# First version of a two-layer GNN kernel: edge MLPs in split float32r, indirect row gathers, one-hot windowed segment sums and layer norms, pipelined over five engines with hand-written semaphores

A Trainium2 kernel in raw Bass, reviewed for correctness before it was run.

## The reference

~~~python
import numpy as np
import jax
import jax.numpy as jnp
def _softmax(x, axis=-1):
    return jax.nn.softmax(x, axis=axis)
def _gelu(x):
    return jax.nn.gelu(x, approximate=True)
def _silu(x):
    return jax.nn.silu(x)
def _sigmoid(x):
    return jax.nn.sigmoid(x)
def _layernorm(x, axis=-1, eps=1e-05):
    m = jnp.mean(x, axis=axis, keepdims=True)
    v = jnp.var(x, axis=axis, keepdims=True)
    return (x - m) / jnp.sqrt(v + eps)
def _scatter_add(tgt, idx, src, axis=0):
    return tgt.at[idx].add(src)
def _segment_sum(src, seg, n):
    return jax.ops.segment_sum(src, seg, n)
kernel_name = 'mk_gnn_resnorm_d2_gnn_r32_7a5b5e'
def setup_inputs(seed: int=0):
    np.random.seed(seed)
    _w = jnp.asarray
    def _rec_inputs():
        import jax
        import jax.numpy as jnp
        _gk = jax.random.key(seed)
        x = -8.776e-05 + 1 * jax.random.normal(jax.random.fold_in(_gk, 1), (625, 256), jnp.float32)
        _s = jax.random.randint(jax.random.fold_in(_gk, 2), (10000,), 0, 625, jnp.int32)
        _d = jax.random.randint(jax.random.fold_in(_gk, 3), (10000,), 0, 625, jnp.int32)
        _loop = jnp.arange(625, dtype=jnp.int32)
        src = jnp.concatenate([_s, _d, _loop])
        dst = jnp.concatenate([_d, _s, _loop])
        _o = jnp.argsort(dst, stable=True)
        src = src[_o]
        dst = dst[_o]
        edge_attr_256 = -8.513e-05 + 0.999844 * jax.random.normal(jax.random.fold_in(_gk, 12), (20625, 256), jnp.float32)
        edge_attr_64 = 0.000312547 + 1.00004 * jax.random.normal(jax.random.fold_in(_gk, 13), (20625, 64), jnp.float32)
        return (x, src, dst, edge_attr_256, edge_attr_64)
    x, src, dst, edge_attr_256, edge_attr_64 = _rec_inputs()
    def _L0_gnn_setup():
        import jax, jax.numpy as jnp
        import numpy as np
        N_NODES = 625
        N_EDGES = 10000
        IN_F = 256
        OUT_F = 256
        EDGE_F = 256
        def _mlp2(x, W1, b1, W2, b2):
            return jax.nn.relu(x @ W1 + b1) @ W2 + b2
        key = jax.random.key(seed)
        ks = jax.random.split(key, 12)
        def lin(k, fan_in, shape):
            bound = 1.0 / np.sqrt(fan_in)
            return jax.random.uniform(k, shape, jnp.float32, -bound, bound)
        node_feat = jax.random.normal(ks[0], (N_NODES, IN_F), jnp.float32)
        edge_feat = jax.random.normal(ks[1], (N_EDGES, EDGE_F), jnp.float32)
        src = jax.random.randint(ks[2], (N_EDGES,), 0, N_NODES, jnp.int32)
        dst = jax.random.randint(ks[3], (N_EDGES,), 0, N_NODES, jnp.int32)
        We1 = lin(ks[4], EDGE_F, (EDGE_F, 2 * EDGE_F))
        be1 = lin(ks[5], EDGE_F, (2 * EDGE_F,))
        We2 = lin(ks[6], 2 * EDGE_F, (2 * EDGE_F, IN_F))
        be2 = lin(ks[7], 2 * EDGE_F, (IN_F,))
        Wn1 = lin(ks[8], IN_F, (IN_F, 2 * IN_F))
        bn1 = lin(ks[9], IN_F, (2 * IN_F,))
        Wn2 = lin(ks[10], 2 * IN_F, (2 * IN_F, OUT_F))
        bn2 = lin(ks[11], 2 * IN_F, (OUT_F,))
        eps = jnp.zeros((1,), jnp.float32)
        return {'node_feat': node_feat, 'edge_feat': edge_feat, 'src': src, 'dst': dst, 'We1': We1, 'be1': be1, 'We2': We2, 'be2': be2, 'Wn1': Wn1, 'bn1': bn1, 'Wn2': Wn2, 'bn2': bn2, 'eps': eps}
    _L0_gnn_all = _L0_gnn_setup()
    _L0_gnn_in = {k: v for k, v in _L0_gnn_all.items() if k in ('We1', 'be1', 'We2', 'be2', 'Wn1', 'bn1', 'Wn2', 'bn2', 'eps')}
    del _L0_gnn_all
    def _L1_gnn_setup():
        import jax, jax.numpy as jnp
        import numpy as np
        N, E, H, DE = (10000, 250000, 256, 64)
        EPS = 1e-05
        def _lin_init(k, fan_in, shape):
            s = 1.0 / np.sqrt(fan_in)
            return jax.random.uniform(k, shape, jnp.float32, -s, s)
        key = jax.random.key(seed)
        ks = jax.random.split(key, 12)
        x = jax.random.normal(ks[0], (N, H), jnp.float32)
        edge_index = jax.random.randint(ks[1], (2, E), 0, N)
        edge_attr = jax.random.normal(ks[2], (E, DE), jnp.float32)
        d_in = H + DE
        W1 = _lin_init(ks[3], d_in, (d_in, H))
        b1 = _lin_init(ks[4], d_in, (H,))
        W2 = _lin_init(ks[5], H, (H, H))
        b2 = _lin_init(ks[6], H, (H,))
        Wg = _lin_init(ks[7], d_in, (d_in, H))
        bg = _lin_init(ks[8], d_in, (H,))
        gamma = jnp.ones((H,), jnp.float32)
        beta = jnp.zeros((H,), jnp.float32)
        return {'x': x, 'edge_index': edge_index, 'edge_attr': edge_attr, 'W1': W1, 'b1': b1, 'W2': W2, 'b2': b2, 'Wg': Wg, 'bg': bg, 'gamma': gamma, 'beta': beta}
    _L1_gnn_all = _L1_gnn_setup()
    _L1_gnn_in = {k: v for k, v in _L1_gnn_all.items() if k in ('W1', 'b1', 'W2', 'b2', 'Wg', 'bg', 'gamma', 'beta')}
    del _L1_gnn_all
    return {'x': x, 'src': src, 'dst': dst, 'edge_attr_256': edge_attr_256, 'edge_attr_64': edge_attr_64, 'L0_gnn_We1': _L0_gnn_in['We1'], 'L0_gnn_be1': _L0_gnn_in['be1'], 'L0_gnn_We2': _L0_gnn_in['We2'], 'L0_gnn_be2': _L0_gnn_in['be2'], 'L0_gnn_Wn1': _L0_gnn_in['Wn1'], 'L0_gnn_bn1': _L0_gnn_in['bn1'], 'L0_gnn_Wn2': _L0_gnn_in['Wn2'], 'L0_gnn_bn2': _L0_gnn_in['bn2'], 'L0_gnn_eps': _L0_gnn_in['eps'], 'L1_gnn_W1': _L1_gnn_in['W1'], 'L1_gnn_b1': _L1_gnn_in['b1'], 'L1_gnn_W2': _L1_gnn_in['W2'], 'L1_gnn_b2': _L1_gnn_in['b2'], 'L1_gnn_Wg': _L1_gnn_in['Wg'], 'L1_gnn_bg': _L1_gnn_in['bg'], 'L1_gnn_gamma': _L1_gnn_in['gamma'], 'L1_gnn_beta': _L1_gnn_in['beta']}
def reference(x, src, dst, edge_attr_256, edge_attr_64, L0_gnn_We1, L0_gnn_be1, L0_gnn_We2, L0_gnn_be2, L0_gnn_Wn1, L0_gnn_bn1, L0_gnn_Wn2, L0_gnn_bn2, L0_gnn_eps, L1_gnn_W1, L1_gnn_b1, L1_gnn_W2, L1_gnn_b2, L1_gnn_Wg, L1_gnn_bg, L1_gnn_gamma, L1_gnn_beta):
    import jax
    import jax.numpy as jnp
    def _L0_gnn_ref(node_feat, edge_feat, src, dst, We1, be1, We2, be2, Wn1, bn1, Wn2, bn2, eps):
        import jax, jax.numpy as jnp
        import numpy as np
        N_NODES = 625
        N_EDGES = 10000
        IN_F = 256
        OUT_F = 256
        EDGE_F = 256
        def _mlp2(x, W1, b1, W2, b2):
            return jax.nn.relu(x @ W1 + b1) @ W2 + b2
        e = _mlp2(edge_feat, We1, be1, We2, be2)
        msg = jax.nn.relu(node_feat[src] + e)
        out_h = jax.ops.segment_sum(msg, dst, num_segments=N_NODES)
        out = _mlp2((1.0 + eps[0]) * node_feat + out_h, Wn1, bn1, Wn2, bn2)
        return out
    def _L1_gnn_ref(x, edge_index, edge_attr, W1, b1, W2, b2, Wg, bg, gamma, beta):
        import jax, jax.numpy as jnp
        import numpy as np
        N, E, H, DE = (10000, 250000, 256, 64)
        EPS = 1e-05
        def _lin_init(k, fan_in, shape):
            s = 1.0 / np.sqrt(fan_in)
            return jax.random.uniform(k, shape, jnp.float32, -s, s)
        src, dst = (edge_index[0], edge_index[1])
        ei = jnp.concatenate([x[src], edge_attr], axis=-1)
        core = jnp.maximum(ei @ W1 + b1, 0.0) @ W2 + b2
        gate = jax.nn.sigmoid(ei @ Wg + bg)
        msg = gate * core
        agg = jax.ops.segment_sum(msg, dst, num_segments=x.shape[0])
        out = agg + x
        mu = jnp.mean(out, axis=-1, keepdims=True)
        var = jnp.var(out, axis=-1, keepdims=True)
        out = (out - mu) * jax.lax.rsqrt(var + EPS) * gamma + beta
        return out
    edge_index = jnp.stack([src, dst])
    x = _layernorm(x + _L0_gnn_ref(x, edge_attr_256, src, dst, L0_gnn_We1, L0_gnn_be1, L0_gnn_We2, L0_gnn_be2, L0_gnn_Wn1, L0_gnn_bn1, L0_gnn_Wn2, L0_gnn_bn2, L0_gnn_eps), axis=-1)
    x = _layernorm(x + _L1_gnn_ref(x, edge_index, edge_attr_64, L1_gnn_W1, L1_gnn_b1, L1_gnn_W2, L1_gnn_b2, L1_gnn_Wg, L1_gnn_bg, L1_gnn_gamma, L1_gnn_beta), axis=-1)
    return x
_drawn_inputs = setup_inputs
def setup_inputs(seed=0):
    import zlib
    import numpy as np
    out = dict(_drawn_inputs(seed))
    spreads = {'L1_gnn_gamma': (1.0, 0.2), 'L1_gnn_beta': (0.0, 0.1)}
    factors = {'L0_gnn_be1': 5.742, 'L0_gnn_bn1': 8.0, 'L0_gnn_bn2': 8.0, 'L1_gnn_bg': 6.117}
    for name, (base, spread) in spreads.items():
        noise = np.random.default_rng([zlib.crc32(name.encode()), seed]).standard_normal(out[name].shape)
        drawn = base * np.exp(spread * noise) if base else spread * noise
        out[name] = jnp.asarray(drawn.astype(out[name].dtype))
    for name, factor in factors.items():
        out[name] = (out[name] * factor).astype(out[name].dtype)
    return out
~~~

## The kernel

A first version; none has passed the check yet.

The kernel runs both message-passing layers over 41 blocks of 512 destination-sorted edges. Each fp32 operand of the edge MLPs is split into a float32r high and low part, so that several matmul passes recover nearly fp32 accuracy. Source rows are gathered by indirect DMA through a double-buffered index slot. Messages are summed into a 64-node window by one-hot matmuls, with a general path if a block spans more nodes. Five peeled steps fill the pipeline, an engine loop covers the pairs of blocks after them, and node MLPs and norms run between and after the edge phases.

~~~python
from contextlib import ExitStack
import concourse.bass as bass
from concourse import mybir
F32 = mybir.dt.float32
F32R = mybir.dt.float32r
I32 = mybir.dt.int32
U32 = mybir.dt.uint32
ALU = mybir.AluOpType
ACT = mybir.ActivationFunctionType
AX = mybir.AxisListType
P = 128
NODES = 625
NT = 5
NP = NODES // NT
NHALF = (320, 305)
EDGES = 20625
BLK = 512
TPB = BLK // P
NBLK = -(-EDGES // BLK)
TILES = NBLK * TPB
FULL_TILES = EDGES // P
TAIL = EDGES - FULL_TILES * P
D = 256
KD = D // P
HID = 512
KH = HID // P
DE = 64
WIN = 64
NWIN = -(-NODES // WIN)
ACC = NODES + WIN - 1
LN_EPS = 1e-5
PAD_DST = -100000
LAG = 5
PAIRS = (NBLK - LAG) // 2
assert LAG + 2 * PAIRS == NBLK and 2 * DE == P
def run_steps(eng, step, last, first=0, pairs=PAIRS):
    for b in range(first, LAG):
        step(b, b // 2, b % 2)
    with eng.Fori(0, pairs) as i:
        step(2 * i + LAG, i + LAG // 2, LAG % 2)
        step(2 * i + LAG + 1, i + (LAG + 1) // 2, (LAG + 1) % 2)
    for b in range(LAG + 2 * pairs, last + 1):
        step(b, b // 2, b % 2)
def at_least(b, k):
    return b >= k if isinstance(b, int) else True
def inside(b):
    return 0 <= b < NBLK if isinstance(b, int) else True
def gnn_two_layers(nc, x, xT, src, dst, dst_first, efT, eaT, We1, be1, We2, be2, Wn1, bn1, Wn2, bn2, eps,
                   W1, b1, W2, b2, Wg, bg, gamma, beta, out):
    with ExitStack() as ctx:
        def sb(name, shape, dt=F32):
            return ctx.enter_context(nc.sbuf_tensor(name, shape, dt))
        def sem(name):
            return ctx.enter_context(nc.semaphore(name))
        def two(name):
            return [sem(name + "0"), sem(name + "1")]
        xtab = nc.dram_tensor("xtab", [NODES, D], F32, kind="Internal").ap()
        ptab = nc.dram_tensor("ptab", [NODES, 2 * D], F32, kind="Internal").ap()
        we1_raw = sb("we1_raw", [P, KD, HID])
        we1 = [sb(f"we1_{n}", [P, KD, HID], F32R) for n in "hl"]
        we2 = [sb(f"we2_{n}", [P, KH, D], F32R) for n in "hl"]
        we2_raw = sb("we2_raw", [P, KH, D])
        w2_raw = sb("w2_raw", [P, KD, D])
        w2 = [sb(f"w2_{n}", [P, KD, D], F32R) for n in "hl"]
        wp_raw = sb("wp_raw", [P, 2 * D])
        wp_hi = sb("wp_hi", [P, 2 * D], F32R)
        wp = sb("wp", [P, 2 * D], F32R)
        wx = sb("wx", [P, KD, 2 * D])
        wn1 = sb("wn1", [P, KD, HID])
        wn2 = sb("wn2", [P, KH, D])
        b2pad_raw = sb("b2pad_raw", [P, D])
        b2hi = sb("b2hi", [P, D], F32R)
        b2lo = sb("b2lo", [P, D], F32R)
        ones_r = sb("ones_r", [P, P], F32R)
        be1c = sb("be1c", [P, KH])
        bn1c = sb("bn1c", [P, KH])
        be2b = sb("be2b", [P, D])
        bn2r = sb("bn2r", [1, D])
        bpr = sb("bpr", [1, 2 * D])
        ones1 = sb("ones1", [1, P])
        ones_f = sb("ones_f", [P, P])
        gamma_b = sb("gamma_b", [P, D])
        beta_b = sb("beta_b", [P, D])
        epsp1 = sb("epsp1", [P, 1])
        ident = sb("ident", [P, P])
        xn = sb("xn", [NP, NT, D])
        acc = sb("acc", [P, KD, ACC])
        hT = sb("hT", [P, KD, NODES])
        yn = sb("yn", [NP, NT, D])
        xb2 = yn
        x1 = sb("x1", [NP, NT, D])
        stats = sb("stats", [NP, NT, 6])
        mv = sb("mv", [NP, NT, 2])
        sd = sb("sd", [NP, NT])
        rstd = sb("rstd", [NP, NT])
        src_all = sb("src_all", [P, TILES], I32)
        src_slot = sb("src_slot", [P, 2, TPB], I32)
        dst_i = sb("dst_i", [P, TILES], I32)
        dst_f = sb("dst_f", [P, TILES])
        dst_r = sb("dst_r", [P, TILES])
        first_i = sb("first_i", [1, NBLK], I32)
        first_f = sb("first_f", [1, NBLK])
        clamp = sb("clamp", [P, TILES])
        off = sb("off", [P, 1])
        off_i = sb("off_i", [1, 1], I32)
        iota = sb("iota", [P, NWIN * WIN])
        raw = sb("raw", [P, 2, KD, BLK])
        xh = sb("xh", [P, 2, KD, BLK], F32R)
        xl = sb("xl", [P, 2, KD, BLK], F32R)
        hf = sb("hf", [P, 2, BLK])
        hh = sb("hh", [P, 2, KH, BLK], F32R)
        hl = sb("hl", [P, 2, KH, BLK], F32R)
        xg = sb("xg", [P, 2, TPB, 2 * D])
        mf_gate = sb("mf_gate", [P, 2, 2, TPB, D])
        mf = mf_gate[:, 0, :, :, :]
        gate = mf_gate[:, 1, :, :, :]
        mh = sb("mh", [P, 2, TPB, D], F32R)
        ml = sb("ml", [P, 2, TPB, D], F32R)
        r1T = xg[:, :, :, :].rearrange("p a t d -> p (a t d)")[:, 0:KH * NODES].rearrange("p (k n) -> p k n", k=KH)
        pt = mf_gate[0:NP, :, :, :, :].rearrange("p g a t d -> p (g a t d)")[:, 0:NT * 2 * D].rearrange("p (t d) -> p t d", t=NT)
        onehot = sb("onehot", [P, 2, TPB, WIN], F32R)
        bank = [ctx.enter_context(nc.psum_tensor(f"bank{i}", [P, 512], F32)) for i in range(8)]
        s_we1, s_we2, s_w2, s_wp = sem("s_we1"), sem("s_we2"), sem("s_w2"), sem("s_wp")
        s_b2, s_small, s_x, s_idx, s_src, s_nodew = sem("s_b2"), sem("s_small"), sem("s_x"), sem("s_idx"), sem("s_src"), sem("s_nodew")
        s_xtab, s_ptab, s_out = sem("s_xtab"), sem("s_ptab"), sem("s_out")
        pool_const, dve_const = sem("pool_const"), sem("dve_const")
        hi_w, lo_w = sem("hi_w"), sem("lo_w")
        xb2_ready, prep, base_ps, off_ps, flag_ready = sem("xb2_ready"), sem("prep"), sem("base_ps"), sem("off_ps"), sem("flag_ready")
        L = [{n: sem(f"{n}_l{k}") for n in
              ("hi_done", "lo_done", "h_mm", "h_evac", "hl_done", "z_mm", "m_done", "mh_done", "ml_done",
               "slot_done", "oh_done", "sc_mm", "acc_done", "u_mm", "hg_done", "t_mm", "rh_done", "rl_done",
               "gate_done", "sc_seen", "all_summed")} for k in range(2)]
        loaded = [two("loaded_l0_"), two("loaded_l1_")]
        gathered = [two("gathered_l0_"), two("gathered_l1_")]
        acc_zero, h0_ready, n1_mm, r1_done, n2_mm, y_done, ln, sq, x1_done = (sem(n) for n in (
            "acc_zero", "h0_ready", "n1_mm", "r1_done", "n2_mm", "y_done", "ln", "sq", "x1_done"))
        lnstep = sem("lnstep")
        xt_mm, xt_done, p_mm, p_done, fin_mm, fin_done, res_done = (sem(n) for n in (
            "xt_mm", "xt_done", "p_mm", "p_done", "fin_mm", "fin_done", "res_done"))
        block = ctx.enter_context(nc.Block())
        def rows(w, n):
            return w.rearrange("(k p) n -> p k n", p=P)
        @block.sync
        def _(sp):
            def load0(b, half, q):
                if at_least(b, 2):
                    sp.wait_ge(L[0]["lo_done"], b - 1)
                sp.dma_start(raw[:, q, :, :], efT[:, :, bass.ds(b * BLK, BLK)]).then_inc(loaded[0][q], 16)
            def load1(b, half, q):
                if at_least(b, 2):
                    sp.wait_ge(L[1]["lo_done"], b - 1)
                else:
                    sp.wait_ge(L[0]["lo_done"], NBLK)
                sp.dma_start(raw[0:DE, q, 0, :], eaT[:, bass.ds(b * BLK, BLK)]).then_inc(loaded[1][q], 16)
                sp.dma_start(raw[DE:P, q, 0, :], eaT[:, bass.ds(b * BLK, BLK)]).then_inc(loaded[1][q], 16)
            sp.dma_start(we1_raw[:, :, :], rows(We1, HID)).then_inc(s_we1, 16)
            load0(0, 0, 0)
            sp.dma_start(xn[:, :, :], x.rearrange("(t p) d -> p t d", p=NP)).then_inc(s_x, 16)
            sp.dma_start(be2b[:, :], be2.partition_broadcast(P)).then_inc(s_x, 16)
            sp.dma_start(dst_i[:, :], dst).then_inc(s_idx, 16)
            sp.dma_start(first_i[:, :], dst_first).then_inc(s_idx, 16)
            sp.dma_start(src_all[:, :], src).then_inc(s_src, 16)
            sp.dma_start(we2_raw[:, :, :], rows(We2, D)).then_inc(s_we2, 16)
            load0(1, 0, 1)
            sp.wait_ge(xb2_ready, NT)
            sp.dma_start(xtab.rearrange("(t p) d -> p t d", p=NP), xb2[:, :, :]).then_inc(s_xtab, 16)
            sp.dma_start(w2_raw[:, :, :], rows(W2, D)).then_inc(s_w2, 16)
            for h in range(2):
                for g, w in enumerate((W1, Wg)):
                    sp.dma_start(wp_raw[h * DE:(h + 1) * DE, g * D:(g + 1) * D], w[D:D + DE, :]).then_inc(s_wp, 16)
            sp.wait_ge(pool_const, 2)
            sp.dma_start(b2pad_raw[0:1, :], b2).then_inc(s_b2, 16)
            for g, w in enumerate((W1, Wg)):
                sp.dma_start(wx[:, :, g * D:(g + 1) * D], rows(w[0:D, :], D)).then_inc(s_nodew, 16)
            sp.dma_start(wn1[:, :, :], rows(Wn1, HID)).then_inc(s_nodew, 16)
            sp.dma_start(wn2[:, :, :], rows(Wn2, D)).then_inc(s_nodew, 16)
            sp.dma_start(hT[:, :, :], rows(xT, NODES)).then_inc(s_nodew, 16)
            sp.dma_start(bn2r[:, :], bn2).then_inc(s_nodew, 16)
            sp.dma_start(bpr[:, 0:D], b1).then_inc(s_nodew, 16)
            sp.dma_start(bpr[:, D:2 * D], bg).then_inc(s_nodew, 16)
            sp.dma_start(gamma_b[:, :], gamma.partition_broadcast(P)).then_inc(s_nodew, 16)
            sp.dma_start(beta_b[:, :], beta.partition_broadcast(P)).then_inc(s_nodew, 16)
            run_steps(sp, load0, NBLK - 1, first=2)
            load1(0, 0, 0)
            load1(1, 0, 1)
            sp.wait_ge(p_done, NT)
            sp.dma_start(ptab.rearrange("(t p) d -> p t d", p=NP), pt[:, :, :]).then_inc(s_ptab, 16)
            run_steps(sp, load1, NBLK - 1, first=2)
            sp.wait_ge(res_done, NT)
            sp.dma_start(out.rearrange("(t p) d -> p t d", p=NP), yn[:, :, :]).then_inc(s_out, 16)
            sp.wait_ge(s_out, 16)
        @block.gpsimd
        def _(pool):
            nc.gpsimd.iota(iota[:, :], [[1, NWIN * WIN]], base=0, channel_multiplier=0,
                           allow_small_or_imprecise_dtypes=True).then_inc(pool_const, 1)
            nc.gpsimd.memset(b2pad_raw[:, :], 0.0).then_inc(pool_const, 1)
            nc.gpsimd.memset(ident[:, :], 0.0).then_inc(pool_const, 1)
            pool.wait_ge(pool_const, 3)
            nc.gpsimd.affine_select(out=ident[:, :], in_=ident[:, :], compare_op=ALU.not_equal, fill=1.0, base=0,
                                    pattern=[[-1, P]], channel_multiplier=1).then_inc(pool_const, 1)
            def slots(k, b, q):
                nc.gpsimd.tensor_copy(src_slot[:, q, :], src_all[:, bass.ds(b * TPB, TPB)]).then_inc(L[k]["slot_done"], 1)
            def gather(k, b, half, q, table, width):
                if at_least(b, 1):
                    pool.wait_ge(gathered[k][1 - q], 64 * (half + (q == 1)))
                if at_least(b, 2):
                    pool.wait_ge(L[k]["m_done" if k == 0 else "t_mm"], (b - 1) * (2 if k == 0 else 1))
                    if k == 1:
                        pool.wait_ge(L[k]["gate_done"], b - 1)
                pool.wait_ge(L[k]["slot_done"], b + 1)
                if not isinstance(b, int) or b + 1 < NBLK:
                    slots(k, b + 1, 1 - q)
                else:
                    slots(k, 0, 1 - q)
                for t in range(TPB):
                    nc.gpsimd.indirect_dma_start(
                        xg[:, q, t, 0:width], None, table,
                        bass.IndirectOffsetOnAxis(ap=src_slot[:, q, t:t + 1].bitcast(U32), axis=0),
                    ).then_inc(gathered[k][q], 16)
            def lo(k, b, q, n):
                pool.wait_ge(L[k]["hi_done"], b + 1)
                if at_least(b, 2):
                    pool.wait_ge(L[k]["h_mm" if k == 0 else "u_mm"], (b - 1) * TPB)
                elif k == 1:
                    pool.wait_ge(L[0]["h_mm"], NBLK * KH)
                nc.gpsimd.tensor_tensor(xl[:, q, 0:n, :], raw[:, q, 0:n, :], xh[:, q, 0:n, :].bitcast(F32),
                                        ALU.subtract).then_inc(L[k]["lo_done"], 1)
            def step0(b, half, q):
                if inside(b):
                    gather(0, b, half, q, xtab, D)
                if inside(b + 1) if isinstance(b, int) else True:
                    lo(0, b + 1, 1 - q, KD)
            pool.wait_ge(s_src, 16)
            slots(0, 0, 0)
            pool.wait_ge(s_xtab, 16)
            lo(0, 0, 0, KD)
            for b in range(LAG):
                step0(b, b // 2, b % 2)
            with pool.Fori(0, PAIRS - 1) as i:
                step0(2 * i + LAG, i + 1, 1)
                step0(2 * i + LAG + 1, i + 2, 0)
            step0(NBLK - 2, (NBLK - 2) // 2, 1)
            step0(NBLK - 1, (NBLK - 1) // 2, 0)
            def step1(b, half, q):
                gather(1, b, half, q, ptab, 2 * D)
                if not isinstance(b, int) or inside(b + 1):
                    lo(1, b + 1, 1 - q, 1)
            pool.wait_ge(gathered[0][0], 64 * ((NBLK + 1) // 2))
            pool.wait_ge(L[0]["slot_done"], NBLK + 1)
            slots(1, 0, 0)
            lo(1, 0, 0, 1)
            pool.wait_ge(L[0]["m_done"], 2 * NBLK)
            pool.wait_ge(s_ptab, 16)
            run_steps(pool, step1, NBLK - 1, pairs=PAIRS - 1)
        @block.scalar
        def _(act):
            act.dma_start(be1c[:, :], be1).then_inc(s_small, 16)
            act.dma_start(bn1c[:, :], bn1).then_inc(s_small, 16)
            act.dma_start(epsp1[:, :], eps.partition_broadcast(P)).then_inc(s_small, 16)
            def hi(k, b, half, q, n):
                act.wait_ge(loaded[k][q], (16 if k == 0 else 32) * (half + 1))
                if at_least(b, 2):
                    act.wait_ge(L[k]["h_mm" if k == 0 else "u_mm"], (b - 1) * TPB)
                    act.wait_ge(L[k]["lo_done"], b - 1)
                elif k == 1:
                    act.wait_ge(L[0]["h_mm"], NBLK * KH)
                nc.scalar.activation(xh[:, q, 0:n, :], raw[:, q, 0:n, :], ACT.Copy).then_inc(L[k]["hi_done"], 1)
            act.wait_ge(s_we1, 16)
            nc.scalar.activation(we1[0][:, :, :], we1_raw[:, :, :],
                                 ACT.Copy).then_inc(hi_w, 1)
            hi(0, 0, 0, 0, KD)
            act.wait_ge(s_we2, 16)
            nc.scalar.activation(we2[0][:, :, :], we2_raw[:, :, :], ACT.Copy).then_inc(hi_w, 1)
            act.wait_ge(s_small, 48)
            def h_chunk(b, q, m):
                n = TPB * b + m
                act.wait_ge(L[0]["h_mm"], n + 1)
                if at_least(b, 2):
                    act.wait_ge(L[0]["z_mm"], 2 * (b - 1))
                nc.scalar.activation(hh[:, q, m, :], bank[m][:, :], ACT.Relu, bias=be1c[:, m:m + 1])
                if m >= 2 or at_least(b, 1):
                    act.wait_ge(L[0]["hl_done"], n - 1)
                nc.scalar.activation(hf[:, m % 2, :], bank[m][:, :], ACT.Relu, bias=be1c[:, m:m + 1]).then_inc(L[0]["h_evac"], 1)
            def mh0(b, q):
                for c in range(2):
                    act.wait_ge(L[0]["m_done"], 2 * b + c + 1)
                    if at_least(b, 2):
                        act.wait_ge(L[0]["sc_seen"], b - 1)
                    nc.scalar.activation(mh[:, q, 2 * c:2 * c + 2, :], mf[:, q, 2 * c:2 * c + 2, :], ACT.Relu).then_inc(L[0]["mh_done"], 1)
            def step0(b, half, q):
                if inside(b):
                    h_chunk(b, q, 0)
                if not isinstance(b, int) or b + 1 < NBLK:
                    hi(0, b + 1, half + (q == 1), 1 - q, KD)
                if inside(b):
                    for m in range(1, KH):
                        h_chunk(b, q, m)
                if inside(b - 1):
                    mh0(b - 1, 1 - q)
            run_steps(act, step0, NBLK + 0, pairs=PAIRS - 1)
            act.wait_ge(s_w2, 16)
            nc.scalar.activation(w2[0][:, :, :], w2_raw[:, :, :], ACT.Copy).then_inc(hi_w, 1)
            act.wait_ge(s_wp, 64)
            nc.scalar.activation(wp_hi[:, :], wp_raw[:, :], ACT.Copy).then_inc(hi_w, 1)
            act.wait_ge(s_b2, 16)
            nc.scalar.activation(b2hi[:, :], b2pad_raw[:, :], ACT.Copy).then_inc(hi_w, 1)
            hi(1, 0, 0, 0, 1)
            for m in range(KH):
                act.wait_ge(n1_mm, m + 1)
                nc.scalar.activation(r1T[:, m, 0:NHALF[0]], bank[2 * (m % 2)][:, 0:NHALF[0]], ACT.Relu, bias=bn1c[:, m:m + 1]).then_inc(r1_done, 1)
                nc.scalar.activation(r1T[:, m, NHALF[0]:NODES], bank[2 * (m % 2) + 1][:, 0:NHALF[1]], ACT.Relu, bias=bn1c[:, m:m + 1]).then_inc(r1_done, 1)
            def roots(k):
                act.wait_ge(ln, k)
                nc.scalar.activation(sd[:, :], mv[:, :, 1], ACT.Sqrt).then_inc(sq, 1)
            roots(1)
            def gates(b, half, q):
                act.wait_ge(L[1]["hg_done"], TPB * (b + 1))
                if at_least(b, 2):
                    act.wait_ge(L[1]["m_done"], 2 * (b - 1))
                nc.scalar.activation(gate[:, q, :, :], xg[:, q, :, D:2 * D], ACT.Sigmoid).then_inc(L[1]["gate_done"], 1)
            def rh(b, q):
                for k in range(KD):
                    act.wait_ge(L[1]["t_mm"], b + 1)
                    if at_least(b, 2):
                        act.wait_ge(L[1]["z_mm"], 2 * (b - 1))
                    nc.scalar.activation(hh[:, q, k, :], bank[2 + k][:, :], ACT.Relu).then_inc(L[1]["rh_done"], 1)
            def mh1(b, q):
                for c in range(2):
                    act.wait_ge(L[1]["m_done"], 2 * b + c + 1)
                    if at_least(b, 2):
                        act.wait_ge(L[1]["sc_seen"], b - 1)
                    nc.scalar.activation(mh[:, q, 2 * c:2 * c + 2, :], mf[:, q, 2 * c:2 * c + 2, :], ACT.Copy).then_inc(L[1]["mh_done"], 1)
            def step1(b, half, q):
                if not isinstance(b, int) or b + 1 < NBLK:
                    hi(1, b + 1, half + (q == 1), 1 - q, 1)
                if inside(b - 1):
                    gates(b - 1, half, 1 - q)
                if inside(b - 2):
                    mh1(b - 2, q)
                if inside(b - 1):
                    rh(b - 1, 1 - q)
            run_steps(act, step1, NBLK + 1, pairs=PAIRS - 1)
            roots(2)
            roots(3)
        @block.tensor
        def _(pe):
            pe.wait_ge(prep, 2)
            nc.tensor.matmul(bank[6][:, 0:NBLK], ones1[0:1, :], first_f[0:1, :], start=True, stop=True).then_inc(base_ps, 1)
            pe.wait_ge(prep, 8)
            nc.tensor.matmul(bank[7][:, 0:1], ones_f[:, :], off[:, :], start=True, stop=True).then_inc(off_ps, 1)
            pe.wait_ge(flag_ready, 1)
            outside = pe.value_load(off_i[0:1, 0:1], min_val=0, max_val=1)
            def scatter(k, b, q, gen):
                S = L[k]
                pe.wait_ge(S["mh_done"], 2 * b + 2)
                pe.wait_ge(S["ml_done"], 2 * b + 2)
                for w in range(NWIN if gen else 1):
                    n = NWIN * b + w if gen else b
                    u = w % 2 if gen else q
                    pe.wait_ge(S["oh_done"], n + 1)
                    if at_least(b, 2) or w >= 2 or (gen and at_least(b, 1)):
                        pe.wait_ge(S["acc_done"], n - 1)
                    for f in range(KD):
                        for t in range(TPB):
                            for part, m in enumerate((mh, ml)):
                                mm = nc.tensor.matmul(bank[6 + u][:, f * WIN:(f + 1) * WIN], m[:, q, t, f * P:(f + 1) * P],
                                                      onehot[:, u, t, :], start=(t == 0 and part == 0),
                                                      stop=(t == TPB - 1 and part == 1))
                    mm.then_inc(S["sc_mm"], 1)
            def h_mm(b, q):
                pe.wait_ge(L[0]["hi_done"], b + 1)
                pe.wait_ge(L[0]["lo_done"], b + 1)
                for m in range(KH):
                    if at_least(b, 1):
                        pe.wait_ge(L[0]["h_evac"], TPB * (b - 1) + m + 1)
                    passes = [(k, w, v) for k in range(KD) for w, v in ((0, xh), (0, xl), (1, xh))]
                    for n, (k, w, v) in enumerate(passes):
                        mm = nc.tensor.matmul(bank[m][:, :], we1[w][:, k, m * P:(m + 1) * P], v[:, q, k, :],
                                              start=(n == 0), stop=(n == len(passes) - 1))
                    mm.then_inc(L[0]["h_mm"], 1)
            def z_mm(b, q):
                pe.wait_ge(L[0]["hl_done"], TPB * (b + 1))
                for c in range(2):
                    if at_least(b, 1):
                        pe.wait_ge(L[0]["m_done"], 2 * (b - 1) + c + 1)
                    for t in (2 * c, 2 * c + 1):
                        passes = [(k, w, v) for k in range(KH) for v, w in ((hh, 0), (hh, 1), (hl, 0))]
                        for n, (k, w, v) in enumerate(passes):
                            mm = nc.tensor.matmul(bank[4 + c][:, (t % 2) * D:(t % 2 + 1) * D], v[:, q, k, t * P:(t + 1) * P],
                                                  we2[w][:, k, :], start=(n == 0), stop=(n == len(passes) - 1))
                    mm.then_inc(L[0]["z_mm"], 1)
            def layer0(gen):
                def step(b, half, q):
                    if inside(b):
                        h_mm(b, q)
                    if inside(b - 1):
                        z_mm(b - 1, 1 - q)
                    if inside(b - 2):
                        scatter(0, b - 2, q, gen)
                run_steps(pe, step, NBLK + 1)
            pe.wait_ge(hi_w, 2)
            pe.wait_ge(lo_w, 2)
            pe.wait_ge(off_ps, 1)
            with pe.If(outside < 1):
                layer0(False)
            with pe.Else():
                layer0(True)
            pe.wait_ge(s_nodew, 16 * 10)
            pe.wait_ge(h0_ready, 1)
            starts = (0, NHALF[0])
            for m in range(KH):
                if m >= 2:
                    pe.wait_ge(r1_done, 2 * (m - 1))
                for c in range(2):
                    for k in range(KD):
                        mm = nc.tensor.matmul(bank[2 * (m % 2) + c][:, 0:NHALF[c]], wn1[:, k, m * P:(m + 1) * P],
                                              hT[:, k, starts[c]:starts[c] + NHALF[c]], start=(k == 0), stop=(k == KD - 1))
                mm.then_inc(n1_mm, 1)
            pe.wait_ge(r1_done, 2 * KH)
            for t in range(NT):
                if t >= 2:
                    pe.wait_ge(y_done, t - 1)
                nc.tensor.matmul(bank[4 + t % 2][0:NP, 0:D], ones1[0:1, 0:NP], bn2r[:, :], start=True, stop=False)
                for k in range(KH):
                    mm = nc.tensor.matmul(bank[4 + t % 2][0:NP, 0:D], r1T[:, k, t * NP:(t + 1) * NP], wn2[:, k, :],
                                          start=False, stop=(k == KH - 1))
                mm.then_inc(n2_mm, 1)
            for t in range(NT):
                pe.wait_ge(x1_done, t + 1)
                if t >= 2:
                    pe.wait_ge(xt_done, t - 1)
                for k in range(KD):
                    mm = nc.tensor.transpose(bank[t % 2][:, k * P:k * P + NP], x1[:, t, k * P:(k + 1) * P], ident[0:NP, 0:NP])
                mm.then_inc(xt_mm, 1)
            for t in range(NT):
                pe.wait_ge(xt_done, t + 1)
                if t >= 2:
                    pe.wait_ge(p_done, t - 1)
                nc.tensor.matmul(bank[2 + t % 2][0:NP, :], ones1[0:1, 0:NP], bpr[:, :], start=True, stop=False)
                for k in range(KD):
                    mm = nc.tensor.matmul(bank[2 + t % 2][0:NP, :], hT[:, k, t * NP:(t + 1) * NP], wx[:, k, :],
                                          start=False, stop=(k == KD - 1))
                mm.then_inc(p_mm, 1)
            def u_tile(b, q, t):
                if t == 0:
                    pe.wait_ge(L[1]["hi_done"], b + 1)
                    pe.wait_ge(L[1]["lo_done"], b + 1)
                if t >= 2 or at_least(b, 1):
                    pe.wait_ge(L[1]["hg_done"], TPB * b + t - 1)
                for n, v in enumerate((xh, xl)):
                    mm = nc.tensor.matmul(bank[t % 2][:, :], v[:, q, 0, t * P:(t + 1) * P], wp[:, :], start=(n == 0), stop=(n == 1))
                mm.then_inc(L[1]["u_mm"], 1)
            def c_tile(b, q, t):
                c = t // 2
                if t == 0:
                    pe.wait_ge(L[1]["rl_done"], KD * (b + 1))
                if t % 2 == 0 and at_least(b, 1):
                    pe.wait_ge(L[1]["m_done"], 2 * (b - 1) + c + 1)
                passes = [(ones_r[:, :], b2hi[:, :]), (ones_r[:, :], b2lo[:, :])]
                passes += [(v[:, q, k, t * P:(t + 1) * P], w2[w][:, k, :]) for k in range(KD) for v, w in ((hh, 0), (hh, 1), (hl, 0))]
                for n, (lhs, rhs) in enumerate(passes):
                    mm = nc.tensor.matmul(bank[4 + c][:, (t % 2) * D:(t % 2 + 1) * D], lhs, rhs, start=(n == 0), stop=(n == len(passes) - 1))
                if t % 2:
                    mm.then_inc(L[1]["z_mm"], 1)
            def t_mm(b, q):
                pe.wait_ge(L[1]["hg_done"], TPB * (b + 1))
                if at_least(b, 1):
                    pe.wait_ge(L[1]["rl_done"], KD * b)
                for k in range(KD):
                    for t in range(TPB):
                        mm = nc.tensor.transpose(bank[2 + k][:, t * P:(t + 1) * P], xg[:, q, t, k * P:(k + 1) * P], ident[:, :])
                mm.then_inc(L[1]["t_mm"], 1)
            def layer1(gen):
                def step(b, half, q):
                    for t in range(TPB):
                        if inside(b):
                            u_tile(b, q, t)
                        if inside(b - 2):
                            c_tile(b - 2, q, t)
                    if inside(b - 1):
                        t_mm(b - 1, 1 - q)
                    if inside(b - 3):
                        scatter(1, b - 3, 1 - q, gen)
                run_steps(pe, step, NBLK + 2)
            pe.wait_ge(hi_w, 5)
            pe.wait_ge(lo_w, 5)
            with pe.If(outside < 1):
                layer1(False)
            with pe.Else():
                layer1(True)
            pe.wait_ge(L[1]["all_summed"], 1)
            for t in range(NT):
                if t >= 2:
                    pe.wait_ge(fin_done, t - 1)
                for k in range(KD):
                    mm = nc.tensor.transpose(bank[t % 2][0:NP, k * P:(k + 1) * P], acc[:, k, t * NP:(t + 1) * NP], ident[:, :])
                mm.then_inc(fin_mm, 1)
        @block.vector
        def _(dve):
            nprep = [0]
            def p_step(ins):
                nprep[0] += 1
                ins.then_inc(prep, 1)
                dve.wait_ge(prep, nprep[0])
            p_step(nc.vector.memset(ones1[:, :], 1.0))
            dve.wait_ge(s_idx, 32)
            p_step(nc.vector.tensor_copy(first_f[:, :], first_i[:, :]))
            nc.vector.memset(ones_f[:, :], 1.0)
            dve.wait_ge(s_x, 32)
            for t in range(NT):
                nc.vector.tensor_tensor(xb2[:, t, :], xn[:, t, :], be2b[0:NP, :], ALU.add).then_inc(xb2_ready, 1)
            p_step(nc.vector.tensor_copy(dst_f[:, :], dst_i[:, :]))
            dve.wait_ge(base_ps, 1)
            p_step(nc.vector.tensor_tensor(dst_r[:, :].rearrange("p (b t) -> p b t", t=TPB),
                                           dst_f[:, :].rearrange("p (b t) -> p b t", t=TPB),
                                           bank[6][:, 0:NBLK].rearrange("p (b o) -> p b o", o=1).broadcast_to([P, NBLK, TPB]), ALU.subtract))
            p_step(nc.vector.tensor_scalar(clamp[:, :], dst_r[:, :], 0.0, float(WIN - 1), ALU.max, ALU.min))
            p_step(nc.vector.tensor_tensor(clamp[:, :], clamp[:, :], dst_r[:, :], ALU.not_equal))
            p_step(nc.vector.tensor_reduce(off[:, :], clamp[:, 0:FULL_TILES], AX.X, ALU.add))
            p_step(nc.vector.tensor_tensor(off[0:TAIL, :], off[0:TAIL, :], clamp[0:TAIL, FULL_TILES:FULL_TILES + 1], ALU.add))
            dve.wait_ge(off_ps, 1)
            nc.vector.tensor_scalar(off_i[:, :], bank[7][0:1, 0:1], 1.0, None, ALU.min).then_inc(flag_ready, 1)
            dve.wait_ge(hi_w, 1)
            nc.vector.tensor_tensor(we1[1][:, :, :], we1_raw[:, :, :],
                                    we1[0][:, :, :].bitcast(F32), ALU.subtract).then_inc(lo_w, 1)
            dve.wait_ge(hi_w, 2)
            nc.vector.tensor_tensor(we2[1][:, :, :], we2_raw[:, :, :], we2[0][:, :, :].bitcast(F32), ALU.subtract).then_inc(lo_w, 1)
            nc.vector.memset(acc[:, :, :], 0.0).then_inc(acc_zero, 1)
            dve.wait_ge(flag_ready, 1)
            outside = dve.value_load(off_i[0:1, 0:1], min_val=0, max_val=1)
            def one_hot(k, b, q, gen, w=0):
                S = L[k]
                n = NWIN * b + w if gen else b
                u = w % 2 if gen else q
                if at_least(b, 2) or w >= 2 or (gen and at_least(b, 1)):
                    dve.wait_ge(S["sc_mm"], n - 1)
                which = dst_f if gen else dst_r
                nc.vector.tensor_tensor(
                    onehot[:, u, :, :],
                    iota[:, w * WIN:(w + 1) * WIN].rearrange("p (o w) -> p o w", o=1).broadcast_to([P, TPB, WIN]),
                    which[:, bass.ds(b * TPB, TPB)].rearrange("p (t o) -> p t o", o=1).broadcast_to([P, TPB, WIN]),
                    ALU.is_equal).then_inc(S["oh_done"], 1)
            def add_window(k, b, q, gen, w=0):
                S = L[k]
                n = NWIN * b + w if gen else b
                u = w % 2 if gen else q
                dve.wait_ge(S["sc_mm"], n + 1)
                if w >= 1 or at_least(b, 1):
                    dve.wait_ge(S["acc_done"], n)
                else:
                    dve.wait_ge(acc_zero, k + 1)
                first = w * WIN if gen else dve.value_load(first_i[0:1, bass.ds(b, 1)], min_val=0, max_val=NODES - 1)
                width = min(WIN, ACC - w * WIN) if gen else WIN
                where = acc[:, :, first:first + width] if gen else acc[:, :, bass.ds(first, WIN)]
                nc.vector.tensor_tensor(
                    where, where, bank[6 + u][:, 0:KD * WIN].rearrange("p (f w) -> p f w", f=KD)[:, :, 0:width],
                    ALU.add).then_inc(S["acc_done"], 1)
            def scatter(k, b, q, gen):
                if gen:
                    for w in range(NWIN):
                        one_hot(k, b, q, gen, w)
                        add_window(k, b, q, gen, w)
                else:
                    add_window(k, b, q, gen)
                dve.wait_ge(L[k]["acc_done"], (NWIN * (b + 1)) if gen else b + 1)
                nc.vector.memset(off[:, :], 0.0).then_inc(L[k]["sc_seen"], 1)
            def hl_chunk(b, q, m):
                n = TPB * b + m
                dve.wait_ge(L[0]["h_evac"], n + 1)
                if at_least(b, 2):
                    dve.wait_ge(L[0]["z_mm"], 2 * (b - 1))
                nc.vector.tensor_tensor(hl[:, q, m, :], hf[:, m % 2, :], hh[:, q, m, :].bitcast(F32), ALU.subtract).then_inc(L[0]["hl_done"], 1)
            def m0(b, half, q, c):
                dve.wait_ge(L[0]["z_mm"], 2 * b + c + 1)
                if c == 0:
                    dve.wait_ge(gathered[0][q], 64 * (half + 1))
                nc.vector.tensor_tensor(mf[:, q, 2 * c:2 * c + 2, :], bank[4 + c][:, :].rearrange("p (t d) -> p t d", t=2),
                                        xg[:, q, 2 * c:2 * c + 2, 0:D], ALU.add).then_inc(L[0]["m_done"], 1)
            def ml0(b, q, c):
                dve.wait_ge(L[0]["mh_done"], 2 * b + c + 1)
                nc.vector.scalar_tensor_tensor(out=ml[:, q, 2 * c:2 * c + 2, :], in0=mf[:, q, 2 * c:2 * c + 2, :], scalar=0.0,
                                               in1=mh[:, q, 2 * c:2 * c + 2, :].bitcast(F32), op0=ALU.max,
                                               op1=ALU.subtract).then_inc(L[0]["ml_done"], 1)
            def layer0(gen):
                def step(b, half, q):
                    if inside(b - 1) and not gen:
                        one_hot(0, b - 1, 1 - q, gen)
                    if inside(b):
                        for m in range(KH):
                            hl_chunk(b, q, m)
                    if inside(b - 1):
                        hb = half - (q == 0)
                        m0(b - 1, hb, 1 - q, 0)
                        m0(b - 1, hb, 1 - q, 1)
                        ml0(b - 1, 1 - q, 0)
                        ml0(b - 1, 1 - q, 1)
                    if inside(b - 2):
                        scatter(0, b - 2, q, gen)
                run_steps(dve, step, NBLK + 1)
            with dve.If(outside < 1):
                layer0(False)
            with dve.Else():
                layer0(True)
            dve.wait_ge(s_small, 48)
            nc.vector.tensor_scalar(epsp1[:, :], epsp1[:, :], 1.0, None, ALU.add).then_inc(dve_const, 1)
            dve.wait_ge(dve_const, 1)
            dve.wait_ge(s_nodew, 16 * 10)
            nc.vector.scalar_tensor_tensor(out=hT[:, :, :], in0=hT[:, :, :], scalar=epsp1[:, 0:1], in1=acc[:, :, 0:NODES],
                                           op0=ALU.mult, op1=ALU.add).then_inc(h0_ready, 1)
            dve.wait_ge(h0_ready, 1)
            nc.vector.memset(acc[:, :, :], 0.0).then_inc(acc_zero, 1)
            dve.wait_ge(hi_w, 5)
            nc.vector.tensor_tensor(w2[1][:, :, :], w2_raw[:, :, :], w2[0][:, :, :].bitcast(F32), ALU.subtract).then_inc(lo_w, 1)
            nc.vector.tensor_copy(wp[0:DE, :], wp_hi[0:DE, :].bitcast(F32))
            nc.vector.tensor_tensor(wp[DE:P, :], wp_raw[DE:P, :], wp_hi[DE:P, :].bitcast(F32), ALU.subtract).then_inc(lo_w, 1)
            nc.vector.tensor_copy(ones_r[:, :], ones_f[:, :])
            nc.vector.tensor_tensor(b2lo[:, :], b2pad_raw[:, :], b2hi[:, :].bitcast(F32), ALU.subtract).then_inc(lo_w, 1)
            nln = [0]
            def link(ins):
                nln[0] += 1
                ins.then_inc(lnstep, 1)
                dve.wait_ge(lnstep, nln[0])
            def moments(k):
                for t in range(NT):
                    ins = nc.vector.bn_stats(stats[:, t, :], yn[:, t, :])
                link(ins)
                for t in range(NT):
                    ins = nc.vector.bn_aggr(mv[:, t, :], stats[:, t, :])
                link(ins)
                nc.vector.tensor_scalar(mv[:, :, 1], mv[:, :, 1], LN_EPS, None, ALU.add).then_inc(ln, 1)
                dve.wait_ge(sq, k)
                link(nc.vector.reciprocal(rstd[:, :], sd[:, :]))
            for t in range(NT):
                dve.wait_ge(n2_mm, t + 1)
                nc.vector.tensor_tensor(yn[:, t, :], bank[4 + t % 2][0:NP, 0:D], xn[:, t, :], ALU.add).then_inc(y_done, 1)
            dve.wait_ge(y_done, NT)
            moments(1)
            for t in range(NT):
                nc.vector.tensor_scalar(x1[:, t, :], yn[:, t, :], mv[:, t, 0:1], rstd[:, t:t + 1], ALU.subtract, ALU.mult).then_inc(x1_done, 1)
            for t in range(NT):
                dve.wait_ge(xt_mm, t + 1)
                nc.vector.tensor_copy(hT[:, :, t * NP:(t + 1) * NP],
                                      bank[t % 2][:, 0:KD * P].rearrange("p (k n) -> p k n", k=KD)[:, :, 0:NP]).then_inc(xt_done, 1)
            for t in range(NT):
                dve.wait_ge(p_mm, t + 1)
                nc.vector.tensor_copy(pt[:, t, :], bank[2 + t % 2][0:NP, :]).then_inc(p_done, 1)
            def hg(b, half, q, t):
                dve.wait_ge(L[1]["u_mm"], TPB * b + t + 1)
                if t == 0:
                    dve.wait_ge(gathered[1][q], 64 * (half + 1))
                nc.vector.tensor_tensor(xg[:, q, t, :], bank[t % 2][:, :], xg[:, q, t, :], ALU.add).then_inc(L[1]["hg_done"], 1)
            def rl(b, q):
                for k in range(KD):
                    dve.wait_ge(L[1]["rh_done"], KD * b + k + 1)
                    if at_least(b, 2):
                        dve.wait_ge(L[1]["z_mm"], 2 * (b - 1))
                    nc.vector.scalar_tensor_tensor(out=hl[:, q, k, :], in0=bank[2 + k][:, :], scalar=0.0, in1=hh[:, q, k, :].bitcast(F32),
                                                   op0=ALU.max, op1=ALU.subtract).then_inc(L[1]["rl_done"], 1)
            def m1(b, q, c):
                dve.wait_ge(L[1]["z_mm"], 2 * b + c + 1)
                dve.wait_ge(L[1]["gate_done"], b + 1)
                nc.vector.tensor_tensor(mf[:, q, 2 * c:2 * c + 2, :], bank[4 + c][:, :].rearrange("p (t d) -> p t d", t=2),
                                        gate[:, q, 2 * c:2 * c + 2, :], ALU.mult).then_inc(L[1]["m_done"], 1)
            def ml1(b, q, c):
                dve.wait_ge(L[1]["mh_done"], 2 * b + c + 1)
                nc.vector.tensor_tensor(ml[:, q, 2 * c:2 * c + 2, :], mf[:, q, 2 * c:2 * c + 2, :],
                                        mh[:, q, 2 * c:2 * c + 2, :].bitcast(F32), ALU.subtract).then_inc(L[1]["ml_done"], 1)
            def layer1(gen):
                def step(b, half, q):
                    if inside(b):
                        hg(b, half, q, 0)
                        hg(b, half, q, 1)
                    if inside(b - 2):
                        m1(b - 2, q, 0)
                    if inside(b):
                        hg(b, half, q, 2)
                        hg(b, half, q, 3)
                    if inside(b - 2):
                        m1(b - 2, q, 1)
                        if not gen:
                            one_hot(1, b - 2, q, gen)
                        ml1(b - 2, q, 0)
                        ml1(b - 2, q, 1)
                    if inside(b - 1):
                        rl(b - 1, 1 - q)
                    if inside(b - 3):
                        scatter(1, b - 3, 1 - q, gen)
                run_steps(dve, step, NBLK + 2)
            with dve.If(outside < 1):
                layer1(False)
            with dve.Else():
                layer1(True)
            nc.vector.memset(clamp[:, :], 0.0).then_inc(L[1]["all_summed"], 1)
            for t in range(NT):
                dve.wait_ge(fin_mm, t + 1)
                nc.vector.tensor_tensor(yn[:, t, :], bank[t % 2][0:NP, 0:D], x1[:, t, :], ALU.add).then_inc(fin_done, 1)
            dve.wait_ge(fin_done, NT)
            moments(2)
            for t in range(NT):
                link(nc.vector.tensor_scalar(yn[:, t, :], yn[:, t, :], mv[:, t, 0:1], rstd[:, t:t + 1], ALU.subtract, ALU.mult))
                link(nc.vector.tensor_tensor(yn[:, t, :], yn[:, t, :], gamma_b[0:NP, :], ALU.mult))
                link(nc.vector.tensor_tensor(yn[:, t, :], yn[:, t, :], beta_b[0:NP, :], ALU.add))
                link(nc.vector.tensor_tensor(yn[:, t, :], yn[:, t, :], x1[:, t, :], ALU.add))
            moments(3)
            for t in range(NT):
                nc.vector.tensor_scalar(yn[:, t, :], yn[:, t, :], mv[:, t, 0:1], rstd[:, t:t + 1], ALU.subtract, ALU.mult).then_inc(res_done, 1)
def kernel(**inputs):
    import numpy as np
    import concourse.bacc as bacc
    from concourse.bass_utils import run_bass_kernel_spmd
    a = {k: np.ascontiguousarray(v) for k, v in inputs.items()}
    pad = NBLK * BLK - EDGES
    def edge_tiles(v, fill):
        return np.ascontiguousarray(np.concatenate([v, np.full(pad, fill, v.dtype)]).reshape(TILES, P).T)
    def edges_last(v):
        return np.ascontiguousarray(np.concatenate([v, np.zeros((pad, v.shape[1]), v.dtype)]).T)
    l0, l1 = "L0_gnn_", "L1_gnn_"
    arrays = {
        "x": a["x"], "xT": np.ascontiguousarray(a["x"].T),
        "src": edge_tiles(a["src"], 0), "dst": edge_tiles(a["dst"], PAD_DST),
        "dst_first": np.ascontiguousarray(a["dst"][::BLK])[None, :],
        "efT": np.ascontiguousarray(edges_last(a["edge_attr_256"]).reshape(KD, P, NBLK * BLK).transpose(1, 0, 2)),
        "eaT": edges_last(a["edge_attr_64"]),
        "We1": a[l0 + "We1"], "be1": np.ascontiguousarray(a[l0 + "be1"].reshape(KH, P).T),
        "We2": a[l0 + "We2"], "be2": a[l0 + "be2"],
        "Wn1": a[l0 + "Wn1"], "bn1": np.ascontiguousarray(a[l0 + "bn1"].reshape(KH, P).T),
        "Wn2": a[l0 + "Wn2"], "bn2": a[l0 + "bn2"][None, :], "eps": a[l0 + "eps"],
        "W1": a[l1 + "W1"], "b1": a[l1 + "b1"][None, :], "W2": a[l1 + "W2"], "b2": a[l1 + "b2"][None, :],
        "Wg": a[l1 + "Wg"], "bg": a[l1 + "bg"][None, :], "gamma": a[l1 + "gamma"], "beta": a[l1 + "beta"],
    }
    nc = bacc.Bacc("TRN2", target_bir_lowering=False, num_devices=1)
    arrays = {f"in_{k}": v for k, v in arrays.items()}
    aps = [nc.dram_tensor(k, v.shape, mybir.dt.from_np(v.dtype), kind="ExternalInput").ap() for k, v in arrays.items()]
    aps.append(nc.dram_tensor("out_0", (NODES, D), F32, kind="ExternalOutput").ap())
    gnn_two_layers(nc, *aps)
    r = run_bass_kernel_spmd(nc, [arrays], core_ids=[0])
    return r.results[0]["out_0"]
~~~

## The check

The check is the build for the chip, then a run in the instruction-level simulator with its race detector on. The run must end, and the outputs must be finite and agree with the reference within bounds. The ways it can end:

A. it passes
B. a data race: two accesses to the same memory (SBUF, PSUM or DRAM) that nothing orders, a PSUM bank conflict among them
C. a semaphore race: a wait that different increments can meet, or an increment or clear that is not ordered with a wait and can change what the wait sees
D. deadlock or hang: instructions wait on each other for ever, whether the build finds the cycle, the simulator stops, or the run times out
E. NaN or inf turns up in an output or on the way
F. wrong values: finite, but they differ from the reference by more than the check allows
G. a read of memory that was never written or still holds another tile's data, or an access out of bounds
H. the build refuses the kernel: no space, an operand or instruction that the hardware rules do not allow, or a check of the builder such as low-precision accumulation
I. the chip stops the program with an error

## The review, before the run

**Space and build.** The SBUF tensors sum to about 205,400 bytes per partition, under the roughly 208 KiB left after DMA scratch. All eight PSUM banks are allocated, and no matmul output exceeds one bank. Every float32r matmul operand is written through a float32r tensor. Each Vector instruction has at most one PSUM tensor input, and no Pool instruction or DMA touches PSUM.

**Prologue.** `prep` reaches 2 before the base matmul and 8 before the `off` matmul. `s_nodew` receives ten DMAs and is awaited at 160. `hi_w` and `lo_w` both reach 2 before layer 0 and 5 before layer 1. These are safe.

**Layer 0 buffers.**
- `raw` and `xh` are freed by `lo_done >= b-1`, plus `h_mm` for `xh`.
- `hf` is freed by `hl_done >= n-1`.
- `hh` and `hl` are freed by `z_mm >= 2(b-1)`.
- Banks 0–3 are freed by `h_evac`, banks 4–5 by `m_done`, and banks 6–7 by `acc_done >= n-1`.
- `mh` is freed by `sc_seen`. `ml` and `mf` follow Vector order and `mh_done`.

**Layer 1.** `xg` waits for `t_mm` and `gate_done`, `gate` waits for `m_done`, and banks 2–3 wait for `rl_done`. Walking step b on all five engines gives no cycle. The `r1T` and `pt` aliases are ordered through `h0_ready`, `p_done` and `s_ptab`.

**Numerics and uninitialised reads.** Padding edges gather row 0 and have a zero one-hot row. The highest window start, 624 + 64, equals `ACC`. The norms follow the reference.

**Least trusted: the index slots in Pool's hand-written layer-0 loop.** `run_steps` passes `i + LAG // 2` and `i + (LAG + 1) // 2`, which are i+2 and i+3 for `LAG = 5`. Pool's own loop writes

`step0(2 * i + LAG, i + 1, 1)` and `step0(2 * i + LAG + 1, i + 2, 0)`.

Those halves fit a lag of 3 and are one too small here. `half` feeds this wait:

`pool.wait_ge(gathered[k][1 - q], 64 * (half + (q == 1)))`.

Take i = 0, b = 5, q = 1. Block 4 used `src_slot[:, 0]`, and its completion brings `gathered[0][0]` to 192 (blocks 0, 2 and 4). The wait asks for 64·(1+1) = 128, which block 2 already met. `slots(0, 6, 0)` then overwrites `src_slot[:, 0, :]`, while block 4's four indirect DMAs may still be using it as their index operand.

No other wait closes the gap:
- `m_done >= 8` covers blocks 0–3.
- `slot_done >= 6` covers only the slot copies.
- The preceding `lo(0, 5, ...)` waits for `hi_done >= 6` and `h_mm >= 16`.
- Block 4's gather is first consumed by `m0(4)`, which none of these require.

The next step has the same defect: b = 6 asks `gathered[0][1]` for 128 where block 5 gives 192. It recurs on every trip from b = 5 to 38. The peeled steps, the last two blocks and layer 1 pass correct halves.

Issuing a DMA is not its completion. The Trainium skill's DMA page gives the full completion count as the ordering a kernel can rely on. A detector that holds the offset operand as read until that count will report the `tensor_copy` write against the DMA read.

The `xg` data stays ordered. `m_done >= 2(b-1)` proves that block b-2 was gathered and consumed, so same-parity gathers never overlap. For the same reason the `gathered` counts stay unambiguous, so this is not a semaphore race. Wrong indices would be a consequence of the same unordered pair.

The main escape is that the simulator treats the offsets as read by Pool at issue. Program order would then cover the overwrite.

Chances: A 10%, B 70%, C 5%, D 3%, E 1%, F 3%, G 1%, H 6%, I 1%.

Forecast: B

## The result

The version failed with a data race.

~~~text
RaceCondition: Single-core race (core 0)
WRITE(src_slot) without proper synchronization with prior op READ(src_slot) that updates gathered_l0_0 to 144, but this WRITE only waited on gathered_l0_0 >= 128.
Prior Instruction I-254 :  PL DMACopy out=[dt.float32@xg_set:[[4096, 128], [1, 256]]] in=[dt.float32@xtab_set:[[256, 625], [1, 256]], dt.uint32@src_slot_set:[[8, 128], [1, 1]], R[Pool_last_index_252]] queue=qPoolDynamic mode=Copy oob_is_err=True cce_op=AluOpType.bypass single_packet=False ant_dge_precooked=False  update:S[gathered_l0_0]+=16
Current Instruction I-287 :  PL TensorCopy out=[dt.int32@src_slot_set:[[8, 128], [1, 4]]] in=[dt.int32@src_all_set:R[Pool_tmp_292][[164, 128], [1, 4]]]  update:S[slot_done_l0]++1
~~~

## The repair

A later version passed the same check. Against the failing version:

~~~diff
--- before.py
+++ after.py
@@ -234,13 +234,7 @@
             slots(0, 0, 0)
             pool.wait_ge(s_xtab, 16)
             lo(0, 0, 0, KD)
-            for b in range(LAG):
-                step0(b, b // 2, b % 2)
-            with pool.Fori(0, PAIRS - 1) as i:
-                step0(2 * i + LAG, i + 1, 1)
-                step0(2 * i + LAG + 1, i + 2, 0)
-            step0(NBLK - 2, (NBLK - 2) // 2, 1)
-            step0(NBLK - 1, (NBLK - 1) // 2, 0)
+            run_steps(pool, step0, NBLK - 1, pairs=PAIRS - 1)
             def step1(b, half, q):
                 gather(1, b, half, q, ptab, 2 * D)
                 if not isinstance(b, int) or inside(b + 1):
~~~

## Why

The fault is in the Pool engine's hand-written layer-0 loop:

`step0(2 * i + LAG, i + 1, 1)`
`step0(2 * i + LAG + 1, i + 2, 0)`

The second argument, `half`, should be the block number divided by two. With `LAG = 5` the blocks are 2i+5 and 2i+6, so the halves should be i+2 and i+3. Both are one too small.

In `step0`, `half` goes only to `gather`. There it sets only this wait:

`pool.wait_ge(gathered[k][1 - q], 64 * (half + (q == 1)))`

That wait must show that block b−1 has finished with its index slot. The slot is then refilled for block b+1 by `slots(k, b + 1, 1 - q)`. Each block issues four indirect DMAs of 16 counts each, which makes 64 per block.

The numbers in the message can be counted out.
- `gathered_l0_0` counts the even blocks. Blocks 0 and 2 bring it to 128, and block 4's four DMAs bring it to 144, 160, 176 and 192.
- The prior read "updates gathered_l0_0 to 144". It is therefore block 4's first DMA, t = 0, which reads `src_slot[:, 0, 0:1]`. Block 4 is the last peeled step.
- The loop's first step has i = 0, b = 5, q = 1 and half = 1. It waits for 64·(1+1) = 128, a count that block 2 already supplied.
- It then calls `slots(0, 6, 0)`, whose `tensor_copy` writes `src_slot[:, 0, :]`. This is the reported WRITE, which "only waited on gathered_l0_0 >= 128".

No other wait covers block 4's reads. At b = 5 the `m_done` wait is for 8, which covers blocks 0 to 3. `slot_done` counts only the slot copies.

Program order on Pool did not satisfy the detector either. It holds the index operand as read until the DMA's semaphore count has been waited for.

The repair replaces the hand-written sequence with `run_steps(pool, step0, NBLK - 1, pairs=PAIRS - 1)`. That helper computes the halves as `i + LAG // 2` and `i + (LAG + 1) // 2`, which are i+2 and i+3.

At b = 5 the wait becomes 64·(2+1) = 192, the full count of block 4. At b = 6 it becomes 64·3 = 192 on `gathered_l0_1`, the full count of block 5. Later trips follow in the same way. The slot is then refilled only after every DMA that used it has completed, so this cures the race and does not merely silence the check.

The rest of the replaced text behaves as before. The five peeled steps are the same. The loop still runs 17 trips, over blocks 5 to 38. The last two steps are still blocks 39 and 40 with halves 19 and 20. Only the two loop halves matter, and changing them in place to `i + 2` and `i + 3` would be equivalent (not run).

The message shows one pair only. That the odd slot and the later trips raced as well follows from the arithmetic and is not shown by a run. No run shows whether the failing version would have produced wrong numbers.

## On a chip

It could do harm, by inference: the Trainium skill's page "GPSIMD Engine Reference" says that a pair of Q7 cores generates the descriptors of a Pool DMA, and that other cores may start the next Pool instruction before a slower core has finished the previous one. A slot copy could then replace index rows that block 4's gather has not yet read, so that wrong but valid rows are fetched. No chip run is shown, and the pages do not say when the offsets of an indirect DMA are read, so how often this would happen is open.

## The review in hindsight

The review was right in letter and in place. The deciding step was to compare the hand-written halves with those of `run_steps`: "Those halves fit a lag of 3 and are one too small here." It then put numbers on one trip: "The wait asks for 64·(1+1) = 128, which block 2 already met."

The tool reported the same buffer, the same semaphore and the same wait value. The 144 in its message is the first DMA of the block 4 gather that the review named.

The review also went through the other waits on that path, `m_done`, `slot_done` and those inside `lo`, and showed that none reaches block 4's gather. It separated this from a semaphore race by showing that the counts stay unambiguous.

It left open whether the simulator treats the offsets as read at issue, and the message answers that it does not. No real flaw shows in this part.

## What to carry to other kernels

When a pipeline helper derives a block's ordinal from the loop index and a peel depth, any hand-copied version of that loop must be recomputed for the same depth; put the first loop trip's numbers next to the last peeled step's. For each wait that frees a double-buffered slot, check that its value equals the semaphore's cumulative count once the last user has completed, because a value one round too low is met early and nothing stalls. Treat the index operand of an indirect DMA as read until the DMA's full completion count has arrived, as the detector does here: refilling it needs a wait or an explicit drain on Pool that proves that completion, even when the DMA and the refill are issued by the same engine.
